# A change to a kernel

A Trainium2 kernel in Tile for eight cores. Each change is traced through the code before it is run; then its result is given, and at the end why.

## The inputs

From the reference program:

~~~python
kernel_name = 'mk_adaln_ffn_d1_seqx_r2_1dd338'
~~~

The reference program's inputs, by name, type and shape, before any split over the cores:

~~~text
x: bfloat16 [4, 1024, 512]
cond_512: bfloat16 [4, 256]
L0_cond_W: bfloat16 [1536, 512]
L0_cond_b: bfloat16 [512]
L0_ffn_w1: bfloat16 [2048, 512]
L0_ffn_b1: bfloat16 [2048]
L0_ffn_w2: bfloat16 [512, 2048]
L0_ffn_b2: bfloat16 [512]
~~~

## The kernel

This version passes the check below.

~~~python
import concourse.bass as bass
import concourse.tile as tile
from concourse import mybir
from concourse.libnrt import (
    PhysicalAddress,
    get_dma_mask_from_physical,
    logical_to_physical_core_id,
)
ALL = ("core_a", "core_b", "hbm")
BF = mybir.dt.bfloat16
HF = mybir.dt.float16
F32 = mybir.dt.float32
I32 = mybir.dt.int32
OP = mybir.AluOpType
ACTF = mybir.ActivationFunctionType
AX = mybir.AxisListType
EPS = 1e-8
MAG16 = 1536.0
OFF = 1024.0
MAG32 = 12582912.0
LAST = 320
CHUNKS = [(0, 0, 512), (1, 0, 256), (1, 256, 512), (2, 0, 256), (2, 256, 512), (3, 0, 256), (3, 256, 512)]
def input_shard_spec():
    return {
        "x": (("core_a", "core_b"), "hbm", None),
        "L0_cond_b": (ALL,),
        "L0_ffn_w1": (ALL, None),
        "L0_ffn_b1": (ALL,),
        "L0_ffn_w2": (ALL, None),
        "L0_ffn_b2": (ALL,),
    }
def kernel(tc, ins, outs):
    nc = tc.nc
    x, cond, W, cb = ins["x"], ins["cond_512"], ins["L0_cond_W"], ins["L0_cond_b"]
    w1, b1, w2, b2 = ins["L0_ffn_w1"], ins["L0_ffn_b1"], ins["L0_ffn_w2"], ins["L0_ffn_b2"]
    out = outs[0]
    V, A, G, T, S = nc.vector, nc.scalar, nc.gpsimd, nc.tensor, nc.sync
    with (
        tc.sbuf_pool(name="sb", bufs=1) as sb,
        tc.psum_pool(name="acc", bufs=5) as pacc,
        tc.psum_pool(name="pt", bufs=2) as ppt,
        tc.psum_pool(name="pm", bufs=1) as ppm,
        tc.manual_schedule(),
    ):
        def st(shape, dt, name):
            return sb.tile(shape, dt, name=name)
        xn = st([128, 4, 512], BF, "xn")
        wn1 = st([128, 2, 512], BF, "wn1")
        W0 = st([128, 4, 512], BF, "W0")
        W12 = st([128, 8, 64], BF, "W12")
        wn2 = st([128, 1024], BF, "wn2")
        cnd = st([4, 256], BF, "cnd")
        cbs = st([1, 64], BF, "cbs")
        b1c = st([128, 2], BF, "b1c")
        b2c = st([64, 1], BF, "b2c")
        xs = st([128, 4], F32, "xs")
        xsall = st([128, 8, 4], F32, "xsall")
        cs = st([64, 8], F32, "cs")
        call = st([64, 8, 8], F32, "call")
        m1 = st([128, 1], F32, "m1")
        m1all = st([128, 9], F32, "m1all")
        m2 = st([128, 1], F32, "m2")
        m2all = st([128, 9], F32, "m2all")
        w1m = [st([128, 518], HF, f"w1m{j}") for j in range(2)]
        w1all = [st([128, 8, 518], HF, f"w1all{j}") for j in range(2)]
        w2m = st([128, 1408], HF, "w2m")
        w2all = st([128, 8, 1408], HF, "w2all")
        land = [st([128, 8, b - a], BF, f"land{i}") for i, (t, a, b) in enumerate(CHUNKS)]
        m1r = m1all[:, 0:8].rearrange("p (r f) -> p r f", f=1)
        m2r = m2all[:, 0:8].rearrange("p (r f) -> p r f", f=1)
        xv = x.rearrange("o (t p) d -> p (o t) d", p=128)
        Wv = W.rearrange("(k p) o -> p k o", p=128)
        wv = w1.rearrange("(j p) d -> p j d", p=128)
        S.dma_start(out=xn[:, 0:2, :], in_=xv[:, 0:2, :])
        A.dma_start(out=xn[:, 2:4, :], in_=xv[:, 2:4, :])
        S.dma_start(out=W0[:, 0:2, :], in_=Wv[:, 0:2, :])
        A.dma_start(out=wn1[:, 0, :], in_=wv[:, 0, :])
        pid_s = S.partition_id()
        A.dma_start(out=W0[:, 2:4, :], in_=Wv[:, 2:4, :])
        A.dma_start(out=cnd[:], in_=cond[:, :])
        S.dma_start(out=W12[:], in_=Wv[:, 4:12, bass.ds(pid_s * 64, 64)])
        S.dma_start(out=cbs[:], in_=cb.rearrange("(o d) -> o d", o=1))
        S.dma_start(out=b1c[:], in_=b1.rearrange("(j p) -> p j", p=128))
        S.dma_start(out=b2c[:], in_=b2.rearrange("(d o) -> d o", o=1))
        S.dma_start(out=wn1[:, 1, :], in_=wv[:, 1, :])
        for hh in range(2):
            S.dma_start(
                out=wn2[64 * hh : 64 * hh + 64, :], in_=w2[:, 1024 * hh : 1024 * hh + 1024]
            )
        id32 = st([128, 128], F32, "id32")
        G.memset(id32[:], 0.0)
        G.affine_select(
            out=id32[:], in_=id32[:], compare_op=OP.not_equal, fill=1.0, base=0,
            pattern=[[-1, 128]], channel_multiplier=1,
        )
        dz = st([128, 512], BF, "dz")
        V.memset(dz[:], 0.0)
        onesb = st([1, 8], BF, "onesb")
        V.memset(onesb[:, 0:4], 1.0)
        V.memset(onesb[:, 4:8], 0.0)
        offc = st([128, 1], F32, "offc")
        V.memset(offc[:], OFF)
        V.memset(m1all[:, 8:9], EPS / 255.0)
        V.memset(m2all[:, 8:9], EPS / 255.0)
        actw = st([128, 1], F32, "actw")
        A.activation(actw[:], offc[:], ACTF.Relu)
        pid_v = V.partition_id()
        idb = st([128, 128], BF, "idb")
        V.tensor_copy(idb[:], id32[:])
        idh = st([128, 128], HF, "idh")
        V.tensor_copy(idh[:], id32[:])
        id255 = st([128, 128], F32, "id255")
        V.tensor_scalar(id255[:], id32[:], 1.0 / 255.0, None, op0=OP.mult)
        ones = st([128, 128], F32, "ones")
        G.memset(ones[:], 1.0)
        d2 = st([128, 3, 64], F32, "d2")
        G.memset(d2[64:128, 1:3, :], 0.0)
        idst = st([128, 64], F32, "idst")
        G.tensor_tensor(idst[:], id32[:, 0:64], id32[:, 64:128], op=OP.add)
        def warm(n):
            p = ppt.tile([128, 512], F32, name="pd", tag="pt")
            for _ in range(n):
                T.matmul(p[:], dz[:, 0:128], dz[:], start=True, stop=True)
        with tc.collective(
            replica_groups=[list(range(8))],
            sems=14,
            shared_outs=[xsall[:], call[:], m1r, m2r, w1all[0][:], w1all[1][:], w2all[:]]
            + [l[:] for l in land],
        ) as cc:
            sx, sc_, sm1, sm2, sw1a, sw1b, sw2 = cc.sems[:7]
            sg = cc.sems[7:14]
            def send(dst, src, sem, acq, pattern="R p f -> S p R f"):
                n = cc.remote_dma_broadcast_einops(dst, src, remote_sem=sem, repeat=pattern)
                cc.wait_inc(sem, n, acquire=[acq])
            warm(5)
            xT = st([128, 4, 512], BF, "xT")
            pT = [
                pool.tile([128, 512], BF, name="pxT", tag=tag)
                for pool, tag in ((ppt, "pt"), (ppt, "pt"), (ppm, "pm"), (pacc, "acc"))
            ]
            for t, k in [(t, k) for t in (0, 1) for k in range(4)] + [
                (t, k) for k in range(4) for t in (2, 3)
            ]:
                T.transpose(
                    pT[k][:, t * 128 : t * 128 + 128], xn[:, t, k * 128 : k * 128 + 128], idb[:]
                )
            def xevac(k):
                if k % 2:
                    A.activation(xT[:, k, :], pT[k][:], ACTF.Identity, accum_out=xs[:, k : k + 1])
                else:
                    V.tensor_scalar(
                        xT[:, k, :], pT[k][:], 0.0, 0.0, op0=OP.add, op1=OP.add,
                        accum_out=xs[:, k : k + 1],
                    )
            iw1 = st([128, 2], F32, "iw1")
            am1 = st([128, 2], F32, "am1")
            wq1 = st([128, 2, 512], HF, "wq1")
            wc1 = st([128, 2, 512], HF, "wc1")
            ks1 = st([128, 2], F32, "ks1")
            ew1 = [w1m[j][:, 512:518].bitcast(F32) for j in range(2)]
            def w1_max(j):
                c = slice(j, j + 1)
                V.tensor_reduce(
                    am1[:, c], wn1[:, j, :], axis=AX.X, op=OP.max, apply_absolute_value=True
                )
            def w1_scale(j):
                c = slice(j, j + 1)
                V.tensor_scalar(ew1[j][:, 0:1], am1[:, c], EPS, 1.0 / 127.0, op0=OP.max, op1=OP.mult)
                V.reciprocal(iw1[:, c], ew1[j][:, 0:1])
            def w1_quant(j):
                c = slice(j, j + 1)
                V.tensor_scalar(
                    wq1[:, j, :], wn1[:, j, :], iw1[:, c], MAG16, op0=OP.mult, op1=OP.add
                )
            def w1_sum(j):
                c = slice(j, j + 1)
                V.tensor_scalar(
                    wc1[:, j, :], wq1[:, j, :], -MAG16, 0.0, op0=OP.add, op1=OP.add,
                    accum_out=ks1[:, c],
                )
            def w1_extra(j):
                c = slice(j, j + 1)
                V.tensor_tensor(ew1[j][:, 2:3], b1c[:, c], iw1[:, c], op=OP.mult)
                V.tensor_scalar(ew1[j][:, 1:2], ks1[:, c], OFF, None, op0=OP.mult)
            def w1_send(j):
                pw = ppt.tile([128, 4, 128], HF, name="pw1", tag="pt")
                for k in range(4):
                    T.transpose(pw[:, k, :], wc1[:, j, k * 128 : k * 128 + 128], idh[:])
                A.copy(w1m[j][:, 0:512], pw[:].rearrange("p k f -> p (k f)"))
            def w1_trigger(j):
                send(
                    w1all[j][:].bitcast(I32), w1m[j][:].bitcast(I32), (sw1a, sw1b)[j], w1all[j][:]
                )
            for k in range(4):
                xevac(k)
            send(xsall[:], xs[:], sx, xsall[:])
            w1_max(0)
            w1_scale(0)
            w1_quant(0)
            mn = st([128, 4, 4], F32, "mn")
            mhl = st([128, 4, 8], BF, "mhl")
            xv2 = xsall[:].rearrange("p (b h) k -> p h b k", h=2)
            mk = mn[:].rearrange("p b k -> p k b")
            V.tensor_tensor(mn[:], xv2[:, 0], xv2[:, 1], op=OP.add)
            w1_sum(0)
            V.tensor_scalar(mhl[:, :, 0:4], mk, 1.0 / 1024.0, None, op0=OP.mult)
            w1_extra(0)
            V.scalar_tensor_tensor(
                mhl[:, :, 4:8], mk, 1.0 / 1024.0, mhl[:, :, 0:4], op0=OP.mult, op1=OP.subtract
            )
            pA = [pacc.tile([128, 512], F32, name="pA", tag="acc") for _ in range(4)]
            rm1 = st([128, 5], F32, "rm1")
            def mmA(o, ks):
                for k in ks:
                    T.matmul(
                        pA[o][:], W0[:, k, o * 128 : o * 128 + 128], xT[:, k, :],
                        start=k == 0, stop=k == 3,
                    )
            mmA(0, (0, 1))
            mmA(1, (0, 1))
            mmA(0, (2, 3))
            pc = ppm.tile([128, 2, 4], BF, name="pc", tag="pm")
            for k in range(2):
                T.transpose(pc[:, k, :], cnd[:, k * 128 : k * 128 + 128], idb[0:4, 0:4])
            hid = st([128, 2, 4], BF, "hid")
            A.copy(hid[:], pc[:])
            mmA(1, (2, 3))
            V.reduce_max(rm1[:, 0:1], pA[0][:], axis=AX.X)
            pcs = ppm.tile([64, 8], F32, name="pcs", tag="pm")
            T.matmul(pcs[:], cbs[:], onesb[:], start=True, stop=False)
            for k in range(4):
                T.matmul(pcs[:, 0:4], W12[:, 4 + k, :], hid[:, k % 2, :], start=False, stop=False)
            for k in range(4):
                T.matmul(pcs[:], W12[:, k, :], mhl[:, k, :], start=False, stop=k == 3)
            A.copy(cs[:], pcs[:])
            send(call[:], cs[:], sc_, call[:])
            w1_send(0)
            w1_trigger(0)
            mmA(2, range(4))
            V.reduce_max(rm1[:, 1:2], pA[1][:], axis=AX.X)
            pA3 = [pA[3], pacc.tile([128, 512], F32, name="pA", tag="acc")]
            cuts3 = ((0, LAST), (LAST, 512))
            for i, (a, b) in enumerate(cuts3):
                for k in range(4):
                    T.matmul(
                        pA3[i][:, 0 : b - a], W0[:, k, 384:512], xT[:, k, a:b],
                        start=k == 0, stop=k == 3,
                    )
            warm(3)
            ccol = st([128, 5], F32, "ccol")
            cv = call[:].rearrange("p (o h) b -> p h o b", h=2)
            for hh in range(2):
                V.tensor_tensor(
                    ccol[64 * hh : 64 * hh + 64, 0:4].rearrange("p (o u) -> p o u", u=1),
                    cv[:, hh, :, bass.ds(pid_v // 2, 1)],
                    cv[:, hh, :, bass.ds(pid_v // 2 + 4, 1)],
                    op=OP.add,
                )
            V.reduce_max(rm1[:, 2:3], pA[2][:], axis=AX.X)
            V.tensor_copy(ccol[:, 4:5], ccol[:, 3:4])
            for i, (a, b) in enumerate(cuts3):
                V.reduce_max(rm1[:, 3 + i : 4 + i], pA3[i][:, 0 : b - a], axis=AX.X)
            hm1 = st([128, 5], F32, "hm1")
            v1 = st([128, 1], F32, "v1")
            V.tensor_tensor_reduce(
                out=hm1[:], in0=rm1[:], in1=ccol[:], scale=1.0, scalar=0.0,
                op0=OP.add, op1=OP.max, accum_out=v1[:],
            )
            w1_max(1)
            pmx = ppm.tile([128, 128], F32, name="pmx", tag="pm")
            T.matmul(pmx[:], v1[:].to_broadcast([128, 128]), id255[:], start=True, stop=True)
            V.reduce_max(m1[:], pmx[:], axis=AX.X)
            send(m1r, m1[:], sm1, m1all[:])
            r = st([128, 4, 512], F32, "r")
            for o in range(3):
                A.activation(r[:, o, :], pA[o][:], ACTF.Relu, bias=ccol[:, o : o + 1])
            for i, (a, b) in enumerate(cuts3):
                A.activation(
                    r[:, 3, a:b], pA3[i][:, 0 : b - a], ACTF.Relu, bias=ccol[:, 3:4]
                )
            w1_scale(1)
            w1_quant(1)
            warm(5)
            inv_in = st([128, 1], F32, "inv_in")
            s_in = st([128, 1], F32, "s_in")
            V.reduce_max(s_in[:], m1all[:], axis=AX.X)
            V.reciprocal(inv_in[:], s_in[:])
            rq = st([128, 4, 512], HF, "rq")
            for o in range(4):
                if o == 1:
                    A.activation(rq[:, o, :], r[:, o, :], ACTF.Identity, bias=offc[:], scale=inv_in[:])
                else:
                    V.tensor_scalar(rq[:, o, :], r[:, o, :], inv_in[:], OFF, op0=OP.mult, op1=OP.add)
            sc1 = st([128, 17], F32, "sc1")
            rb1 = st([128, 16], F32, "rb1")
            rk1 = st([128, 16], F32, "rk1")
            bi1 = st([128, 17], F32, "bi1")
            hm2 = st([128, 17], F32, "hm2")
            rm2 = st([128, 17], F32, "rm2")
            h = st([128, 16, 512], F32, "h")
            def coef(j):
                e = w1all[j][:, :, 512:518].bitcast(F32)
                c = slice(8 * j, 8 * j + 8)
                V.tensor_scalar(sc1[:, c], e[:, :, 0], s_in[:], None, op0=OP.mult)
                V.tensor_scalar(rb1[:, c], e[:, :, 2], inv_in[:], MAG32, op0=OP.mult, op1=OP.add)
                V.scalar_tensor_tensor(
                    rk1[:, c], rb1[:, c], -MAG32, e[:, :, 1], op0=OP.add, op1=OP.subtract
                )
                V.tensor_tensor(bi1[:, c], rk1[:, c], sc1[:, c], op=OP.mult)
            p1 = {}
            def mm1(s, k, lo=0, hi=512):
                j, R = divmod(s, 8)
                if k == 0:
                    p1[s, lo] = pacc.tile([128, hi - lo], F32, name="p1", tag="acc")
                T.matmul(
                    p1[s, lo][:], w1all[j][:, R, k * 128 : k * 128 + 128], rq[:, k, lo:hi],
                    start=k == 0, stop=k == 3,
                )
            def evac1(s):
                p = p1[s, 0]
                V.reduce_max(rm2[:, s : s + 1], p[:], axis=AX.X)
                A.activation(
                    h[:, s, :], p[:], ACTF.Relu, bias=bi1[:, s : s + 1], scale=sc1[:, s : s + 1]
                )
            def tile1(s):
                for k in range(4):
                    mm1(s, k)
                evac1(s)
            am2 = st([128, 1], F32, "am2")
            am2b = st([64, 1], F32, "am2b")
            s2c = st([128, 1], F32, "s2c")
            iw2 = st([128, 1], F32, "iw2")
            bw2c = st([64, 1], F32, "bw2c")
            k2c = st([128, 1], F32, "k2c")
            k2m = st([128, 1], F32, "k2m")
            wq2 = st([128, 1024], HF, "wq2")
            wc2 = st([128, 1024], HF, "wc2")
            def w2_max():
                V.tensor_reduce(am2[:], wn2[:], axis=AX.X, op=OP.max, apply_absolute_value=True)
                V.tensor_copy(am2b[:], am2[64:128, :])
            def w2_scale():
                V.tensor_scalar(am2b[:], am2b[:], am2[0:64, :], EPS, op0=OP.max, op1=OP.max)
                for hh in range(2):
                    V.tensor_scalar(
                        s2c[64 * hh : 64 * hh + 64, :], am2b[:], 1.0 / 127.0, None, op0=OP.mult
                    )
                V.reciprocal(iw2[:], s2c[:])
                G.tensor_scalar(wq2[:], wn2[:], iw2[:], MAG16, op0=OP.mult, op1=OP.add)
            def w2_sum():
                V.tensor_scalar(
                    wc2[:], wq2[:], -MAG16, 0.0, op0=OP.add, op1=OP.add, accum_out=k2c[:]
                )
                V.tensor_tensor(bw2c[:], b2c[:], iw2[0:64, :], op=OP.mult)
                V.tensor_scalar(k2m[:], k2c[:], OFF, None, op0=OP.mult)
                G.tensor_scalar(d2[:, 0, :], idst[:], k2m[:], 0.0, op0=OP.mult, op1=OP.add)
                for i, c in ((1, s2c), (2, bw2c)):
                    G.tensor_scalar(
                        d2[0:64, i, :], id32[0:64, 0:64], c[0:64, :], 0.0, op0=OP.mult, op1=OP.add
                    )
            def w2_xpose():
                pw2 = ppt.tile([128, 8, 128], HF, name="pw2", tag="pt")
                for c in range(8):
                    T.transpose(pw2[:, c, :], wc2[:, c * 128 : c * 128 + 128], idh[:])
                V.tensor_copy(w2m[:, 0:1024], pw2[:].rearrange("p c f -> p (c f)"))
            def w2_send():
                pr2 = ppm.tile([128, 192], F32, name="pr2", tag="pm")
                T.matmul(
                    pr2[:], ones[:], d2[:].rearrange("p i d -> p (i d)"), start=True, stop=True
                )
                A.copy(w2m[:, 1024:1408].bitcast(F32), pr2[:])
                send(w2all[:].bitcast(I32), w2m[:].bitcast(I32), sw2, w2all[:])
            coef(0)
            w1_sum(1)
            w1_extra(1)
            for k in range(4):
                mm1(0, k)
                mm1(1, k)
            evac1(0)
            evac1(1)
            w1_send(1)
            w1_trigger(1)
            w2_max()
            tile1(2)
            w2_scale()
            tile1(3)
            tile1(4)
            w2_sum()
            tile1(5)
            for k in range(4):
                mm1(6, k)
            evac1(6)
            w2_xpose()
            for k in range(4):
                mm1(7, k)
            w2_send()
            evac1(7)
            coef(1)
            v2 = st([128, 1], F32, "v2")
            v2p = st([128, 1], F32, "v2p")
            V.tensor_copy(sc1[:, 16:17], sc1[:, 15:16])
            V.tensor_copy(bi1[:, 16:17], bi1[:, 15:16])
            tile1(8)
            for s in range(9, 13):
                tile1(s)
                if s == 11:
                    V.tensor_tensor(hm2[:, 0:11], rm2[:, 0:11], sc1[:, 0:11], op=OP.mult)
            V.tensor_tensor_reduce(
                out=hm2[:, 0:11], in0=hm2[:, 0:11], in1=bi1[:, 0:11], scale=1.0, scalar=0.0,
                op0=OP.add, op1=OP.max, accum_out=v2p[:],
            )
            tile1(13)
            tile1(14)
            for a, b in ((0, LAST), (LAST, 512)):
                for k in range(4):
                    mm1(15, k, a, b)
            V.reduce_max(rm2[:, 15:16], p1[15, 0][:], axis=AX.X)
            V.reduce_max(rm2[:, 16:17], p1[15, LAST][:], axis=AX.X)
            V.tensor_tensor(hm2[:, 11:17], rm2[:, 11:17], sc1[:, 11:17], op=OP.mult)
            V.tensor_tensor_reduce(
                out=hm2[:, 11:17], in0=hm2[:, 11:17], in1=bi1[:, 11:17], scale=1.0, scalar=v2p[:],
                op0=OP.add, op1=OP.max, accum_out=v2[:],
            )
            for a, b in ((0, LAST), (LAST, 512)):
                A.activation(
                    h[:, 15, a:b], p1[15, a][:], ACTF.Relu, bias=bi1[:, 15:16], scale=sc1[:, 15:16]
                )
            warm(3)
            pmy = ppm.tile([128, 128], F32, name="pmy", tag="pm")
            T.matmul(pmy[:], v2[:].to_broadcast([128, 128]), id255[:], start=True, stop=True)
            V.reduce_max(m2[:], pmy[:], axis=AX.X)
            send(m2r, m2[:], sm2, m2all[:])
            warm(5)
            e2 = w2all[:, :, 1024:1408].bitcast(F32)
            km2 = st([128, 8, 64], F32, "km2")
            rb2 = st([128, 8, 64], F32, "rb2")
            xb = st([128, 4, 512], F32, "xb")
            G.tensor_scalar(km2[:], e2[:, :, 0:64], MAG32, 1.0, op0=OP.add, op1=OP.mult)
            inv_h = st([128, 1], F32, "inv_h")
            s_h = st([128, 1], F32, "s_h")
            V.reduce_max(s_h[:], m2all[:], axis=AX.X)
            V.reciprocal(inv_h[:], s_h[:])
            hq = st([128, 4, 16, 128], HF, "hq")
            def quant(t, cuts):
                lo = 0
                for eng, hi in cuts:
                    src = h[:, lo:hi, t * 128 : t * 128 + 128]
                    dst = hq[:, t, lo:hi, :]
                    if eng is A:
                        A.activation(dst, src, ACTF.Identity, bias=offc[:], scale=inv_h[:])
                    else:
                        V.tensor_scalar(dst, src, inv_h[:], OFF, op0=OP.mult, op1=OP.add)
                    lo = hi
            quant(0, [(V, 1), (V, 2), (A, 4), (V, 6), (A, 9), (V, 12), (A, 14), (V, 16)])
            Sr = st([128, 8, 64], F32, "Sr")
            Sf = Sr[:].rearrange("p a b -> p (a b)")
            V.tensor_scalar(Sr[:], e2[:, :, 64:128], s_h[:], None, op0=OP.mult)
            G.tensor_scalar(rb2[:], e2[:, :, 128:192], inv_h[:], MAG32, op0=OP.mult, op1=OP.add)
            G.tensor_tensor(rb2[:], rb2[:], km2[:], op=OP.subtract)
            G.tensor_tensor(rb2[:], rb2[:], Sr[:], op=OP.mult)
            for t in range(4):
                G.tensor_tensor(
                    xb[:, t, :], xn[:, t, :], rb2[:].rearrange("p a b -> p (a b)"), op=OP.add
                )
            ov = out.rearrange("b (h t p) d -> t p (b h) d", h=2, t=4, p=128)
            def pieces(i):
                n = CHUNKS[i][2] - CHUNKS[i][1]
                cuts = {0: (0, 256, n), 5: (0, 128, n), 6: (0, 128, 192, n)}.get(i, (0, n))
                return list(zip(cuts, cuts[1:]))
            o = []
            for i, (t, a, b) in enumerate(CHUNKS):
                if a == 0 and t < 3:
                    quant(t + 1, [(V, 4), (A, 8), (V, 12), (A, 16)])
                y = st([128, b - a], F32, f"y{i}")
                if a == 0:
                    ot = st([128, 512], BF, f"o{t}")
                o.append(ot[:, a:b])
                for lo, hi in pieces(i):
                    p = pacc.tile([128, hi - lo], F32, name="p2", tag="acc")
                    for s in range(16):
                        j, R = divmod(s, 8)
                        hh, c = divmod(2 * R + j, 8)
                        c0 = c * 128 + hh * 64
                        T.matmul(
                            p[:], hq[:, t, s, :],
                            w2all[:, (a + lo) // 64 : (a + hi) // 64, c0 : c0 + 64],
                            start=s == 0, stop=s == 15,
                        )
                    V.tensor_tensor(y[:, lo:hi], p[:], Sf[:, a + lo : a + hi], op=OP.mult)
                    V.tensor_tensor(
                        o[i][:, lo:hi], y[:, lo:hi], xb[:, t, a + lo : a + hi], op=OP.add
                    )
                if t == 3:
                    A.dma_start(out=ov[t, :, 0, a:b], in_=o[i][:])
                elif b == 512:
                    A.dma_start(out=ov[t, :, 0, :], in_=ot[:])
            for arm in tc.SwitchCoreId([mybir.EngineType.Pool, mybir.EngineType.SP], n=256):
                me = arm.logical % 8
                root = logical_to_physical_core_id(
                    arm.logical - me, arm.node_id_4, trn_type="TRN2"
                )
                phys = arm.pa.phys
                if me == 0:
                    total = 0
                    for q in range(1, 8):
                        ph = logical_to_physical_core_id(
                            arm.logical + q, arm.node_id_4, trn_type="TRN2"
                        )
                        total += bin(get_dma_mask_from_physical(ph, root)).count("1")
                    def rest(i):
                        t, a, b = CHUNKS[i]
                        cc.wait_inc(sg[i], total * len(pieces(i)), acquire=[land[i][:]])
                        S.dma_start(out=ov[t, :, 1:8, a:b], in_=land[i][:, 1:8, :])
                    cc.wait_entry_barrier(synchronizes=[l[:] for l in land])
                    for i in range(len(CHUNKS)):
                        rest(i)
                else:
                    pa = PhysicalAddress.from_phys(root, node_id=arm.node_id_4)
                    for i in range(len(CHUNKS)):
                        for lo, hi in pieces(i):
                            cc.remote_dma(
                                land[i][:, me, lo:hi], o[i][:, lo:hi], remote_sem=sg[i],
                                pid=pa.pnc, routing_id=pa.rid,
                                dma_engine_mask=get_dma_mask_from_physical(phys, root),
                            )
~~~

## The check

Each version is built for the chip and then run in the instruction-level simulator with its race detector on. The run must end, and the outputs must be finite and agree with the reference within bounds. A version can fail by a data race, a semaphore race, a deadlock, NaN or inf, wrong values, a read of memory that it has not written, or a refusal by the build. The simulator fills memory that was never written with NaN and refuses most reads of bytes that still belong to an earlier tile. Tile gives a tile its slot at its first write; tiles of one tag take their slots in the order in which the code first writes them, while other ready work may be reordered; a deadlock over slots is found when the kernel is built.

## Change 1, to the kernel above

~~~diff
--- before.py
+++ after.py
@@ -37,9 +37,9 @@
     V, A, G, T, S = nc.vector, nc.scalar, nc.gpsimd, nc.tensor, nc.sync
     with (
         tc.sbuf_pool(name="sb", bufs=1) as sb,
-        tc.psum_pool(name="acc", bufs=5) as pacc,
+        tc.psum_pool(name="acc", bufs=4) as pacc,
         tc.psum_pool(name="pt", bufs=2) as ppt,
-        tc.psum_pool(name="pm", bufs=1) as ppm,
+        tc.psum_pool(name="pm", bufs=2) as ppm,
         tc.manual_schedule(),
     ):
         def st(shape, dt, name):
@@ -58,16 +58,17 @@
         cs = st([64, 8], F32, "cs")
         call = st([64, 8, 8], F32, "call")
         m1 = st([128, 1], F32, "m1")
-        m1all = st([128, 9], F32, "m1all")
-        m2 = st([128, 1], F32, "m2")
-        m2all = st([128, 9], F32, "m2all")
-        w1m = [st([128, 518], HF, f"w1m{j}") for j in range(2)]
-        w1all = [st([128, 8, 518], HF, f"w1all{j}") for j in range(2)]
+        m1all = st([128, 8], F32, "m1all")
+        m2 = st([128, 2], F32, "m2")
+        m2all = st([128, 8, 2], F32, "m2all")
+        W1N = (256, 262, 518)
+        w1m = [st([128, n], HF, f"w1m{i}") for i, n in enumerate(W1N)]
+        w1all = [st([128, 8, n], HF, f"w1all{i}") for i, n in enumerate(W1N)]
         w2m = st([128, 1408], HF, "w2m")
         w2all = st([128, 8, 1408], HF, "w2all")
         land = [st([128, 8, b - a], BF, f"land{i}") for i, (t, a, b) in enumerate(CHUNKS)]
-        m1r = m1all[:, 0:8].rearrange("p (r f) -> p r f", f=1)
-        m2r = m2all[:, 0:8].rearrange("p (r f) -> p r f", f=1)
+        m1r = m1all[:].rearrange("p (r f) -> p r f", f=1)
+        m2r = m2all[:]
         xv = x.rearrange("o (t p) d -> p (o t) d", p=128)
         Wv = W.rearrange("(k p) o -> p k o", p=128)
         wv = w1.rearrange("(j p) d -> p j d", p=128)
@@ -100,8 +101,8 @@
         V.memset(onesb[:, 4:8], 0.0)
         offc = st([128, 1], F32, "offc")
         V.memset(offc[:], OFF)
-        V.memset(m1all[:, 8:9], EPS / 255.0)
-        V.memset(m2all[:, 8:9], EPS / 255.0)
+        moff = st([128, 1], F32, "moff")
+        V.memset(moff[:], -MAG16)
         actw = st([128, 1], F32, "actw")
         A.activation(actw[:], offc[:], ACTF.Relu)
         pid_v = V.partition_id()
@@ -109,8 +110,6 @@
         V.tensor_copy(idb[:], id32[:])
         idh = st([128, 128], HF, "idh")
         V.tensor_copy(idh[:], id32[:])
-        id255 = st([128, 128], F32, "id255")
-        V.tensor_scalar(id255[:], id32[:], 1.0 / 255.0, None, op0=OP.mult)
         ones = st([128, 128], F32, "ones")
         G.memset(ones[:], 1.0)
         d2 = st([128, 3, 64], F32, "d2")
@@ -123,12 +122,14 @@
                 T.matmul(p[:], dz[:, 0:128], dz[:], start=True, stop=True)
         with tc.collective(
             replica_groups=[list(range(8))],
-            sems=14,
-            shared_outs=[xsall[:], call[:], m1r, m2r, w1all[0][:], w1all[1][:], w2all[:]]
+            sems=15,
+            shared_outs=[xsall[:], call[:], m1r, m2r, w2all[:]]
+            + [w[:] for w in w1all]
             + [l[:] for l in land],
         ) as cc:
-            sx, sc_, sm1, sm2, sw1a, sw1b, sw2 = cc.sems[:7]
-            sg = cc.sems[7:14]
+            sx, sc_, sm1, sm2, sw2 = cc.sems[:5]
+            sw1 = cc.sems[5:8]
+            sg = cc.sems[8:15]
             def send(dst, src, sem, acq, pattern="R p f -> S p R f"):
                 n = cc.remote_dma_broadcast_einops(dst, src, remote_sem=sem, repeat=pattern)
                 cc.wait_inc(sem, n, acquire=[acq])
@@ -157,7 +158,7 @@
             wq1 = st([128, 2, 512], HF, "wq1")
             wc1 = st([128, 2, 512], HF, "wc1")
             ks1 = st([128, 2], F32, "ks1")
-            ew1 = [w1m[j][:, 512:518].bitcast(F32) for j in range(2)]
+            ew1 = [w1m[1 + j][:, n : n + 6].bitcast(F32) for j, n in ((0, 256), (1, 512))]
             def w1_max(j):
                 c = slice(j, j + 1)
                 V.tensor_reduce(
@@ -182,15 +183,20 @@
                 c = slice(j, j + 1)
                 V.tensor_tensor(ew1[j][:, 2:3], b1c[:, c], iw1[:, c], op=OP.mult)
                 V.tensor_scalar(ew1[j][:, 1:2], ks1[:, c], OFF, None, op0=OP.mult)
-            def w1_send(j):
-                pw = ppt.tile([128, 4, 128], HF, name="pw1", tag="pt")
-                for k in range(4):
-                    T.transpose(pw[:, k, :], wc1[:, j, k * 128 : k * 128 + 128], idh[:])
-                A.copy(w1m[j][:, 0:512], pw[:].rearrange("p k f -> p (k f)"))
-            def w1_trigger(j):
-                send(
-                    w1all[j][:].bitcast(I32), w1m[j][:].bitcast(I32), (sw1a, sw1b)[j], w1all[j][:]
-                )
+            W1K = ((0, (0, 1)), (0, (2, 3)), (1, (0, 1, 2, 3)))
+            pw1 = {}
+            def w1_xpose(i):
+                j, ks = W1K[i]
+                pw1[i] = ppt.tile([128, len(ks), 128], HF, name="pw1", tag="pt")
+                for n, k in enumerate(ks):
+                    T.transpose(pw1[i][:, n, :], wq1[:, j, k * 128 : k * 128 + 128], idh[:])
+            def w1_evac(i):
+                A.activation(
+                    w1m[i][:, 0 : 128 * len(W1K[i][1])], pw1[i][:].rearrange("p k f -> p (k f)"),
+                    ACTF.Identity, bias=moff[:],
+                )
+            def w1_trigger(i):
+                send(w1all[i][:].bitcast(I32), w1m[i][:].bitcast(I32), sw1[i], w1all[i][:])
             for k in range(4):
                 xevac(k)
             send(xsall[:], xs[:], sx, xsall[:])
@@ -234,11 +240,12 @@
                 T.matmul(pcs[:], W12[:, k, :], mhl[:, k, :], start=False, stop=k == 3)
             A.copy(cs[:], pcs[:])
             send(call[:], cs[:], sc_, call[:])
-            w1_send(0)
+            w1_xpose(0)
+            w1_evac(0)
             w1_trigger(0)
             mmA(2, range(4))
             V.reduce_max(rm1[:, 1:2], pA[1][:], axis=AX.X)
-            pA3 = [pA[3], pacc.tile([128, 512], F32, name="pA", tag="acc")]
+            pA3 = [pA[3], ppm.tile([128, 512], F32, name="pA3", tag="pm")]
             cuts3 = ((0, LAST), (LAST, 512))
             for i, (a, b) in enumerate(cuts3):
                 for k in range(4):
@@ -246,8 +253,10 @@
                         pA3[i][:, 0 : b - a], W0[:, k, 384:512], xT[:, k, a:b],
                         start=k == 0, stop=k == 3,
                     )
-            warm(3)
-            ccol = st([128, 5], F32, "ccol")
+            warm(1)
+            w1_xpose(1)
+            warm(1)
+            ccol = st([128, 4], F32, "ccol")
             cv = call[:].rearrange("p (o h) b -> p h o b", h=2)
             for hh in range(2):
                 V.tensor_tensor(
@@ -257,49 +266,68 @@
                     op=OP.add,
                 )
             V.reduce_max(rm1[:, 2:3], pA[2][:], axis=AX.X)
-            V.tensor_copy(ccol[:, 4:5], ccol[:, 3:4])
             for i, (a, b) in enumerate(cuts3):
                 V.reduce_max(rm1[:, 3 + i : 4 + i], pA3[i][:, 0 : b - a], axis=AX.X)
-            hm1 = st([128, 5], F32, "hm1")
-            v1 = st([128, 1], F32, "v1")
+            hm1 = st([128, 3], F32, "hm1")
+            v1 = st([128, 2], F32, "v1")
             V.tensor_tensor_reduce(
-                out=hm1[:], in0=rm1[:], in1=ccol[:], scale=1.0, scalar=0.0,
-                op0=OP.add, op1=OP.max, accum_out=v1[:],
+                out=hm1[:], in0=rm1[:, 0:3], in1=ccol[:, 0:3], scale=1.0, scalar=0.0,
+                op0=OP.add, op1=OP.max, accum_out=v1[:, 0:1],
+            )
+            V.scalar_tensor_tensor(
+                v1[:, 1:2], rm1[:, 4:5], rm1[:, 3:4], ccol[:, 3:4], op0=OP.max, op1=OP.add
             )
             w1_max(1)
-            pmx = ppm.tile([128, 128], F32, name="pmx", tag="pm")
-            T.matmul(pmx[:], v1[:].to_broadcast([128, 128]), id255[:], start=True, stop=True)
+            pmx = ppm.tile([128, 256], F32, name="pmx", tag="pm")
+            for i in (1, 0):
+                T.transpose(
+                    pmx[:, 128 * i : 128 * i + 128], v1[:, i : i + 1].to_broadcast([128, 128]), id32[:]
+                )
             V.reduce_max(m1[:], pmx[:], axis=AX.X)
             send(m1r, m1[:], sm1, m1all[:])
             r = st([128, 4, 512], F32, "r")
             for o in range(3):
                 A.activation(r[:, o, :], pA[o][:], ACTF.Relu, bias=ccol[:, o : o + 1])
+                if o == 1:
+                    w1_evac(1)
             for i, (a, b) in enumerate(cuts3):
                 A.activation(
                     r[:, 3, a:b], pA3[i][:, 0 : b - a], ACTF.Relu, bias=ccol[:, 3:4]
                 )
+            w1_trigger(1)
             w1_scale(1)
             w1_quant(1)
-            warm(5)
+            warm(4)
+            w1_xpose(2)
+            warm(1)
+            def scale_of(s_out, inv_out, every, name):
+                tmp = st([128, every.free_size()], F32, name)
+                V.tensor_scalar(
+                    tmp[:], every, 1.0 / 255.0, EPS / 255.0, op0=OP.mult, op1=OP.max,
+                    accum_out=s_out,
+                )
+                V.reciprocal(inv_out, s_out)
             inv_in = st([128, 1], F32, "inv_in")
             s_in = st([128, 1], F32, "s_in")
-            V.reduce_max(s_in[:], m1all[:], axis=AX.X)
-            V.reciprocal(inv_in[:], s_in[:])
+            scale_of(s_in[:], inv_in[:], m1all[:], "m1s")
             rq = st([128, 4, 512], HF, "rq")
-            for o in range(4):
-                if o == 1:
-                    A.activation(rq[:, o, :], r[:, o, :], ACTF.Identity, bias=offc[:], scale=inv_in[:])
-                else:
-                    V.tensor_scalar(rq[:, o, :], r[:, o, :], inv_in[:], OFF, op0=OP.mult, op1=OP.add)
-            sc1 = st([128, 17], F32, "sc1")
+            A.activation(rq[:, 1, :], r[:, 1, :], ACTF.Identity, bias=offc[:], scale=inv_in[:])
+            w1_evac(2)
+            HALVES = ((0, 256), (256, 512))
+            for o, a, b in [(0, *HALVES[0]), (0, *HALVES[1]), (2, 0, 512), (3, 0, 512)]:
+                V.tensor_scalar(
+                    rq[:, o, a:b], r[:, o, a:b], inv_in[:], OFF, op0=OP.mult, op1=OP.add
+                )
+            sc1 = st([128, 16], F32, "sc1")
             rb1 = st([128, 16], F32, "rb1")
             rk1 = st([128, 16], F32, "rk1")
-            bi1 = st([128, 17], F32, "bi1")
-            hm2 = st([128, 17], F32, "hm2")
-            rm2 = st([128, 17], F32, "rm2")
+            bi1 = st([128, 16], F32, "bi1")
+            hm2 = st([128, 14], F32, "hm2")
+            rm2 = st([128, 18], F32, "rm2")
             h = st([128, 16, 512], F32, "h")
             def coef(j):
-                e = w1all[j][:, :, 512:518].bitcast(F32)
+                n = W1N[1 + j] - 6
+                e = w1all[1 + j][:, :, n : n + 6].bitcast(F32)
                 c = slice(8 * j, 8 * j + 8)
                 V.tensor_scalar(sc1[:, c], e[:, :, 0], s_in[:], None, op0=OP.mult)
                 V.tensor_scalar(rb1[:, c], e[:, :, 2], inv_in[:], MAG32, op0=OP.mult, op1=OP.add)
@@ -312,8 +340,9 @@
                 j, R = divmod(s, 8)
                 if k == 0:
                     p1[s, lo] = pacc.tile([128, hi - lo], F32, name="p1", tag="acc")
+                i, c = (2, k) if j else divmod(k, 2)
                 T.matmul(
-                    p1[s, lo][:], w1all[j][:, R, k * 128 : k * 128 + 128], rq[:, k, lo:hi],
+                    p1[s, lo][:], w1all[i][:, R, c * 128 : c * 128 + 128], rq[:, k, lo:hi],
                     start=k == 0, stop=k == 3,
                 )
             def evac1(s):
@@ -369,16 +398,25 @@
                 )
                 A.copy(w2m[:, 1024:1408].bitcast(F32), pr2[:])
                 send(w2all[:].bitcast(I32), w2m[:].bitcast(I32), sw2, w2all[:])
-            coef(0)
             w1_sum(1)
             w1_extra(1)
+            w1_trigger(2)
             for k in range(4):
-                mm1(0, k)
-                mm1(1, k)
-            evac1(0)
-            evac1(1)
-            w1_send(1)
-            w1_trigger(1)
+                for a, b in HALVES:
+                    for s in (0, 1):
+                        mm1(s, k, a, b)
+            coef(0)
+            for s in (0, 1):
+                for i, (a, b) in enumerate(HALVES):
+                    c = slice(s, s + 1) if i == 0 else slice(16 + s, 17 + s)
+                    V.reduce_max(rm2[:, c], p1[s, a][:], axis=AX.X)
+                    A.activation(
+                        h[:, s, a:b], p1[s, a][:], ACTF.Relu, bias=bi1[:, s : s + 1],
+                        scale=sc1[:, s : s + 1],
+                    )
+                V.tensor_tensor(
+                    rm2[:, s : s + 1], rm2[:, s : s + 1], rm2[:, 16 + s : 17 + s], op=OP.max
+                )
             w2_max()
             tile1(2)
             w2_scale()
@@ -386,19 +424,15 @@
             tile1(4)
             w2_sum()
             tile1(5)
-            for k in range(4):
-                mm1(6, k)
-            evac1(6)
+            tile1(6)
             w2_xpose()
             for k in range(4):
                 mm1(7, k)
             w2_send()
             evac1(7)
             coef(1)
-            v2 = st([128, 1], F32, "v2")
-            v2p = st([128, 1], F32, "v2p")
-            V.tensor_copy(sc1[:, 16:17], sc1[:, 15:16])
-            V.tensor_copy(bi1[:, 16:17], bi1[:, 15:16])
+            v2 = st([128, 2], F32, "v2")
+            v2p = st([128, 2], F32, "v2p")
             tile1(8)
             for s in range(9, 13):
                 tile1(s)
@@ -406,30 +440,47 @@
                     V.tensor_tensor(hm2[:, 0:11], rm2[:, 0:11], sc1[:, 0:11], op=OP.mult)
             V.tensor_tensor_reduce(
                 out=hm2[:, 0:11], in0=hm2[:, 0:11], in1=bi1[:, 0:11], scale=1.0, scalar=0.0,
-                op0=OP.add, op1=OP.max, accum_out=v2p[:],
-            )
+                op0=OP.add, op1=OP.max, accum_out=v2p[:, 0:1],
+            )
+            pmy = [ppm.tile([128, 128], F32, name="pmy", tag="pm") for _ in range(2)]
+            for i in range(2):
+                T.matmul(
+                    pmy[i][:], bi1[:, 14 + i : 15 + i].to_broadcast([128, 128]), id32[:],
+                    is_transpose=True, start=True, stop=False,
+                )
             tile1(13)
+            V.tensor_tensor(hm2[:, 11:14], rm2[:, 11:14], sc1[:, 11:14], op=OP.mult)
+            V.tensor_tensor_reduce(
+                out=hm2[:, 11:14], in0=hm2[:, 11:14], in1=bi1[:, 11:14], scale=1.0,
+                scalar=v2p[:, 0:1], op0=OP.add, op1=OP.max, accum_out=v2p[:, 1:2],
+            )
             tile1(14)
             for a, b in ((0, LAST), (LAST, 512)):
                 for k in range(4):
                     mm1(15, k, a, b)
+            zb = st([128, 1], F32, "zb")
+            V.tensor_tensor(zb[:], v2p[:, 1:2], bi1[:, 14:15], op=OP.subtract)
             V.reduce_max(rm2[:, 15:16], p1[15, 0][:], axis=AX.X)
             V.reduce_max(rm2[:, 16:17], p1[15, LAST][:], axis=AX.X)
-            V.tensor_tensor(hm2[:, 11:17], rm2[:, 11:17], sc1[:, 11:17], op=OP.mult)
-            V.tensor_tensor_reduce(
-                out=hm2[:, 11:17], in0=hm2[:, 11:17], in1=bi1[:, 11:17], scale=1.0, scalar=v2p[:],
-                op0=OP.add, op1=OP.max, accum_out=v2[:],
+            V.scalar_tensor_tensor(
+                v2[:, 0:1], rm2[:, 14:15], sc1[:, 14:15], zb[:], op0=OP.mult, op1=OP.max
+            )
+            V.scalar_tensor_tensor(
+                v2[:, 1:2], rm2[:, 16:17], rm2[:, 15:16], sc1[:, 15:16], op0=OP.max, op1=OP.mult
             )
             for a, b in ((0, LAST), (LAST, 512)):
                 A.activation(
                     h[:, 15, a:b], p1[15, a][:], ACTF.Relu, bias=bi1[:, 15:16], scale=sc1[:, 15:16]
                 )
-            warm(3)
-            pmy = ppm.tile([128, 128], F32, name="pmy", tag="pm")
-            T.matmul(pmy[:], v2[:].to_broadcast([128, 128]), id255[:], start=True, stop=True)
-            V.reduce_max(m2[:], pmy[:], axis=AX.X)
+            warm(2)
+            for i in range(2):
+                T.matmul(
+                    pmy[i][:], v2[:, i : i + 1].to_broadcast([128, 128]), id32[:],
+                    is_transpose=True, start=False, stop=True,
+                )
+                V.reduce_max(m2[:, i : i + 1], pmy[i][:], axis=AX.X)
             send(m2r, m2[:], sm2, m2all[:])
-            warm(5)
+            warm(6)
             e2 = w2all[:, :, 1024:1408].bitcast(F32)
             km2 = st([128, 8, 64], F32, "km2")
             rb2 = st([128, 8, 64], F32, "rb2")
@@ -437,8 +488,7 @@
             G.tensor_scalar(km2[:], e2[:, :, 0:64], MAG32, 1.0, op0=OP.add, op1=OP.mult)
             inv_h = st([128, 1], F32, "inv_h")
             s_h = st([128, 1], F32, "s_h")
-            V.reduce_max(s_h[:], m2all[:], axis=AX.X)
-            V.reciprocal(inv_h[:], s_h[:])
+            scale_of(s_h[:], inv_h[:], m2all[:].rearrange("p r f -> p (r f)"), "m2s")
             hq = st([128, 4, 16, 128], HF, "hq")
             def quant(t, cuts):
                 lo = 0
~~~

### Trace

1. The diff, hunk by hunk.
- Pools: `acc` goes 5 to 4, `pm` 1 to 2, `pt` stays 2.
- Buffers: `m1all` becomes [128,8], `m2` [128,2], `m2all` [128,8,2]. `w1m`/`w1all` become three pieces of 256, 262 and 518 columns.
- Constants: `moff` is new. The EPS columns and `id255` go.
- Collective: 15 semaphores, with `sw1` as a slice of three.
- `pA3[1]` moves to `pm`. Column 4 of `ccol` goes. `v1` has two columns and `pmx` 256.
- `scale_of` replaces two reduce/reciprocal pairs.
- `rq[0]` is quantised in halves, and `sc1`, `bi1`, `hm2`, `rm2` are resized.
- Slabs 0 and 1 run in halves over four `acc` tiles.
- `pmy` becomes two tiles, seeded with `bi1` by a transpose, to which `v2` is added later.

2. PSUM size. 4 + 2 + 2 = 8 banks. The largest tile is [128,512] F32 = 2048 bytes, one bank. `pmx` is 1024 bytes and `pw2` is 8*128*2 = 2048. They fit.

3. `acc` slots. The writing order is pT[3], pA0, pA1, pA2, pA3, then p1. The fifth, pA3, needs pT[3] back. Its reader `xevac(3)` depends only on the transposes. Next come keys (0,0), (1,0), (0,256), (1,256): four tiles open together in four banks. They need pA0..pA3 released by the maxima and the `r` activations, which wait on `ccol`, hence on the condition exchange, and on no later matmul. `tile1(2)` needs (0,0) freed, so it needs `coef(0)`, `reduce_max` and the activation. None of these waits on tensor work after the halves. Later slabs use one tile each and slab 15 two. No cycle here.

4. `pm` slots. The order is pT[2], pc, pcs, pA3[1], pmx, pr2, pmy0, pmy1. pcs takes pT[2]'s slot after `xevac(2)`. pA3[1] takes pc's after `A.copy(hid...)`. pmx takes pcs's after `A.copy(cs...)`. pr2 and the two pmy follow pA3[1], pmx and pr2, whose readers were all issued earlier. `A.copy(w2m[:, 1024:1408]...)` waits only for the matmul in front of it. Both pmy stay live to the end of the phase; does any `pm` tile come between? None is printed, since `warm` uses `pt`.

5. `pt` slots. The order is pd, pT0, pT1, pw1[0], pd, pw1[1], pd, pd (4 matmuls), pw1[2], pd, pw2, pd, pd. If `warm(4)` needs pw1[1]'s slot, it waits for `w1_evac(1)`, which stands behind r[0] and r[1]. Those need `ccol` and pA, all before it. The pmx transposes precede `warm(4)` on the tensor queue, so the maximum is not held up. pw1[2] waits for `w1_quant(1)`, behind `V.reduce_max(m1...)`, whose pmx is already issued. `w1_evac(2)` follows `rq[1]`, which needs `inv_in` and the `sm1` wait. Each core sends m1 before that point, so the peers do not wait in a circle.

6. w1 values. `wq1` holds q + 1536 with |q| about 127 at most: 1409 to 1663, where fp16 steps by 1. An fp16 transpose moves it unchanged. The pairs are dense runs of 128 elements, the case the Trainium skill's PSUM page gives as landing at their own addresses. `ACTF.Identity, bias=moff[:]` gives q exactly. `V.memset(moff[:], -MAG16)` stands ahead. PSUM is read here as fp16 and the write goes to SBUF, which is legal.

7. w1 layout. Piece 0 takes k = 0,1; piece 1 takes k = 2,3 plus 6 extra halves at 256; piece 2 takes k = 0..3 with extras at 512. `ew1` picks w1m[1] at 256 and w1m[2] at 512, byte offsets 512 and 1024, both multiples of 4. Row strides in w1all are 512, 524 and 1036 bytes, all whole words for I32 and F32 views. `coef(0)`: n = 262 - 6 = 256 of w1all[1]. `coef(1)`: n = 512 of w1all[2]. `mm1`: s=0,k=0 gives i,c = 0,0; k=1 gives 0,1; k=2 gives 1,0; k=3 gives 1,1; s=8,k=3 gives 2,3. All agree with `W1K`.

8. Who fills the pieces before sending? w1m[1] gets scale and extras from `w1_scale(0)` and `w1_extra(0)`, data from `w1_evac(1)`, then `w1_trigger(1)`. w1m[2] gets `w1_scale(1)`, `w1_evac(2)`, `w1_extra(1)`, then `w1_trigger(2)`. `ks1` for j=1 comes from `w1_sum(1)` just before. All bytes are written, and each send follows its writers in program order.

9. Semaphores. 5 + 3 + 7 = 15, with `sg = cc.sems[8:15]`. Each of the first eight has one send and one wait, and none is shared.

10. First maximum. `v1[:,0]` = max(0, three sums). `v1[:,1]` = max(rm1[4], rm1[3]) + ccol[3]. The transpose of a broadcast column gives every row the 128 partition values, and both halves of pmx are written before the reduction over 256 columns. The second `T.transpose` may clear the bank's bits, but the PSUM page says data stays, so the first half survives.

11. `scale_of`. The passing `tensor_scalar` with op1=add yields a sum through `accum_out`; does op1=max yield a maximum? `w1_sum` uses op1 that way with an added 0.0. Under that reading the result is max(m/255, EPS/255), whether the floor acts per element or as a seed. The builder's rule is not printed, so a small doubt remains. `free_size()` is also unseen; 8 and 16 are the needed widths, and the `m2all` view is flattened.

12. Halves of slabs 0 and 1. rm2 columns 0 and 1 take the low halves, 16 and 17 the high ones, and the max merges them. Column 16 is rewritten only at slab 15, after that merge on the same engine. Columns 2..14 come from evac1. hm2 0:11 and 11:14 fit in 14, and no read of sc1 or bi1 column 16 remains.

13. The accumulated transpose. Bank 0: `start=True` with bi1[14], then `start=False` with v2[0] = max(rm2[14]*sc1[14], v2p[1] - bi1[14]). The sum is max(rm2[14]*sc1[14] + bi1[14], v2p[1]). Bank 1 gives bi1[15] + max(rm2[16], rm2[15])*sc1[15]; sc1 is positive. Does a transpose accumulate? The PSUM page says a 1- or 2-byte one never does, but these are F32, and it reports that an fp32 transpose sets the bits. A write without the first flag adds where they are set. No other matmul writes those two banks meanwhile. It does not state the fp32 transpose's add outright, so this is the thinnest support.

14. Ordering around pmy. `coef(1)` writes bi1[14:16] before the seed. m2 column 0 is at least about 0 because v2p starts from 0.0. `V.reduce_max(m2[:, 0:1], pmy[0][:])` overlaps the transpose into pmy[1], another bank. The later send takes both columns, [128,2] into [128,8,2].

15. Space. The w1 total is 1036 columns per rank as before. `id255` frees 512 bytes against small additions.

16. Weighing. No slot cycle, unwritten byte or shared semaphore was found, and the arithmetic reproduces the old quantities up to rounding. The riskiest access is the `is_transpose=True, start=False` add into pmy, supported by the `start=True` seed in the same fp32 bank. If it overwrote, the h scale would be wrong and the values with it. Next is op1=max as the accumulating operation. A pass is the forecast.

Verdict before the run: it passes the check (chance of passing: 80 in 100).

### Result

The version passed the check.

## Why change 1 passed

A near version read memory that it had not written, or went out of bounds:

~~~text
concourse.bass_interp.WorkerFailure: Worker process crashed during simulation: 1 (exit code 1), 2 (exit code 1), 3 (exit code 1), 5 (exit code 1), 6 (exit code 1), 7 (exit code 1), 8 (exit code 1)
Worker 1 raised RuntimeError: Attempt to read data for sbuf tensor w1m1_126 (id: 24) accessed memory that's partially uninitialized
(The other workers' errors are in this exception's `raised`, and on stderr.)
~~~

From that version to this one:

~~~diff
--- before.py
+++ after.py
@@ -286,5 +286,4 @@
             V.reduce_max(m1[:], pmx[:], axis=AX.X)
             send(m1r, m1[:], sm1, m1all[:])
-            w1_trigger(1)
             r = st([128, 4, 512], F32, "r")
             for o in range(3):
@@ -296,4 +295,5 @@
                     r[:, 3, a:b], pA3[i][:, 0 : b - a], ACTF.Relu, bias=ccol[:, 3:4]
                 )
+            w1_trigger(1)
             w1_scale(1)
             w1_quant(1)
~~~

The place most easily broken is the send of the middle w1 piece. `w1m[1]` has three groups of writers: `w1_scale(0)` and `w1_extra(0)` fill the extra columns 256 to 261, and `w1_evac(1)` fills columns 0 to 255. That evacuation is written only inside the `for o in range(3)` loop, under `if o == 1:`. Here `w1_trigger(1)` stands after that loop and after the `r[:, 3, a:b]` activations, so the broadcast of `w1m[1][:]` follows every writer of it.

In the near version, `w1_trigger(1)` stood directly after `send(m1r, m1[:], sm1, m1all[:])`, ahead of the loop. The send then came before `w1_evac(1)` in the code, so no write of the 256 data columns preceded its read. Only the 6 extras had been written, which fits the message: `w1m1_126` "accessed memory that's partially uninitialized".

The deciding rule comes from the code and the message: a read depends only on writes that stand before it in the code, and the simulator refuses most reads of never-written bytes, this send's among them. The `wait_inc` inside `send` orders later accesses to the received buffer `w1all[1]`, and says nothing of whether the source is full.

The trace in hindsight. The forecast was right. Step 8 decided it: it lists `w1_evac(1)`, then `w1_trigger(1)`, with the extras from `w1_scale(0)` and `w1_extra(0)`, which is the order the near version lacked. Recounted: 256 + 262 + 518 = 1036 columns, 4 + 2 + 2 = 8 banks, 5 + 3 + 7 = 15 semaphores. Step 11 rested on a guess about `op1=OP.max` with `accum_out`, and on the unseen `free_size()`; step 13 on the fp32 transpose adding with `start=False`. The pass settles the build and simulator side of these. Whether the fp32 transpose adds on a chip is not run.

To carry over. When a send is split into transpose, evacuation and trigger, list the writers of every column of the source buffer and check that each stands before the trigger in the code, including an evacuation tucked inside a loop.
